# A change to a kernel

A Trainium2 kernel in raw Bass. Each change is traced through the code before it is run; then its result is given, and at the end why.

## The inputs

From the reference program:

~~~python
kernel_name = 'mk_sandwich_d1_jaxref_r8_345f2d'
~~~

The reference program's inputs, by name, type and shape:

~~~text
L0_attn_x: float32 [4, 256, 256]
L0_attn_norm_w: float32 [256]
L0_attn_in_proj_w: float32 [1024, 256]
L0_attn_conv_w: float32 [512, 1, 4]
L0_attn_conv_b: float32 [512]
L0_attn_x_proj_w: float32 [33, 512]
L0_attn_dt_w: float32 [512, 1]
L0_attn_dt_b: float32 [512]
L0_attn_A_log: float32 [512, 16]
L0_attn_D_param: float32 [512]
L0_attn_out_proj_w: float32 [256, 512]
L0_ffn_router_weight: float32 [32, 256]
L0_ffn_e_bias: float32 [32]
L0_ffn_Wg: float32 [32, 176, 256]
L0_ffn_Wu: float32 [32, 176, 256]
L0_ffn_Wd: float32 [32, 256, 176]
L0_ffn_sWg: float32 [352, 256]
L0_ffn_sWu: float32 [352, 256]
L0_ffn_sWd: float32 [256, 352]
~~~

## The kernel

This version passes the check below. Parts that the changes do not touch are left out, as marked.

~~~python
from contextlib import ExitStack
import concourse.bass as bass
import numpy as np
from concourse import mybir
ALU = mybir.AluOpType
ACT = mybir.ActivationFunctionType
AX = mybir.AxisListType
F32 = mybir.dt.float32
F32R = mybir.dt.float32r
BF16 = mybir.dt.bfloat16
P = 128
BATCH, SEQ, D = 4, 256, 256
TOK = BATCH * SEQ
NT = TOK // P
HALF = 512
NH = TOK // HALF
TPH = NT // NH
KD = D // P
DI = 512
NQ = DI // P
NS = 16
KC = 4
NX = 2 * NS + 1
EPS = 1e-5
E, I, SI = 32, 176, 352
NG, TKG, TOPK = 8, 4, 8
GE = E // NG
SCALE = 2.5
NBS = (SI + P - 1) // P
NBE = E * I // P
assert NBE * P == E * I
NB = NBS + NBE
WB = 2 * KD * P + D
RING = 3
assert NBS == RING
LEAD = NH * NBS
TAIL = NB % RING
assert TAIL == 2
CW = 3 * E
GATE_BANK, UP_BANK, CW_BANK = (4, 7), 5, 6
SUM_PLACE = [(0, 0), (0, D), (2, 0), (2, D), (4, 0), (5, 0), (6, 0), (7, 0)]
OFF_NW = 0
OFF_CONV = OFF_NW + KD
OFF_CB = OFF_CONV + NQ * KC
OFF_XP = OFF_CB + NQ
OFF_DTW = OFF_XP + NQ * NX
OFF_DTB = OFF_DTW + NQ
OFF_AL = OFF_DTB + NQ
OFF_DP = OFF_AL + NQ * NS
OFF_RW = OFF_DP + NQ
NPAR = OFF_RW + KD * E
def build(nc, x, w_in, params, w_out, e_bias, w_moe, ident_d, sel_row_d, sel_c_d, sel_cw_d, out):
    with ExitStack() as ctx:
        def sb(name, shape, dt=F32):
            return ctx.enter_context(nc.sbuf_tensor(name, shape, dt))
        def sem(name):
            return ctx.enter_context(nc.semaphore(name))
        x_sb = sb("x_sb", [P, NT, D])
        x1 = sb("x1", [P, NT, D])
        wout = sb("wout", [P, NQ, D])
        par = sb("par", [P, NPAR])
        idn = sb("idn", [P, P])
        eb = sb("eb", [P, E])
        stats = sb("stats", [P, NT, 6])
        mv = sb("mv", [P, NT, 2])
        sd = sb("sd", [P, NT])
        rstd = sb("rstd", [P, NT])
        ssq = sb("ssq", [P, NT])
        rms = sb("rms", [P, NT])
        rrms = sb("rrms", [P, NT])
        a_sb = sb("a_sb", [P, NQ * NS])
        xc = sb("xc", [P, NQ, TOK])
        sz = sb("sz", [P, NQ, TOK])
        ddiag = sb("ddiag", [P, NQ, P])
        selrow = sb("selrow", [NX, P])
        selc = sb("selc", [3 * 2 * NS, NS, P], BF16)
        with ExitStack() as early:
            def sbe(name, shape, dt=F32):
                return early.enter_context(nc.sbuf_tensor(name, shape, dt))
            junk = sbe("junk", [P, D])
            xn = sbe("xn", [P, NT, D])
            cacc = sbe("cacc", [P, 2, TOK])
            gap = 2 * NS // 4 * TOK - (D + NT * D + 2 * TOK)
            sbe("gap", [P, gap])
            xnh = sbe("xnh", [P, KD, TOK], F32R)
            xnl = sbe("xnl", [P, KD, TOK], F32R)
            winh = sbe("winh", [P, KD, 2 * DI], F32R)
            winl = sbe("winl", [P, KD, 2 * DI], F32R)
            win = sbe("win", [P, KD, 2 * DI])
        with ExitStack() as scanning:
            def sbs(name, shape, dt=F32):
                return scanning.enter_context(nc.sbuf_tensor(name, shape, dt))
            bbc = sbs("bbc", [P, NS, TOK])
            xs = sbs("xs", [NX, TOK])
            xdt = sbs("xdt", [P, TOK])
            c3 = sbs("c3", [3 * 2 * NS, TOK], BF16)
            sp_abs = sbs("sp_abs", [P, TOK])
            sp_exp = sbs("sp_exp", [P, TOK])
            sp_w = sbs("sp_w", [P, TOK])
            sp_relu = sbs("sp_relu", [P, TOK])
            dt = sbs("dt", [P, 2, TOK])
            dtu = sbs("dtu", [P, 2, TOK])
            dbu = sbs("dbu", [P, 4, TOK])
            with ExitStack() as splitting:
                cmid = splitting.enter_context(nc.sbuf_tensor("cmid", [2 * NS, TOK], BF16))
                cres = splitting.enter_context(nc.sbuf_tensor("cres", [2 * NS, 2, TOK], F32))
            hs = sbs("hs", [P, 4, TOK])
        xn2 = sb("xn2", [P, NT, D])
        x2 = sb("x2", [P, NT, D])
# ... lines 110 to 128 left out
        ps = ctx.enter_context(nc.psum_tensor("ps", [P, 8, HALF], F32))
        def pair(k):
            return ps[:, 2 * k:2 * k + 2, :].rearrange("p a b -> p (a b)")
        b_scratch = nc.dram_tensor("b_scratch", [NS, TOK], F32, kind="Internal").ap()
        s_x = [sem(f"x_loaded{g}") for g in range(NH)]
        s_par = sem("params_loaded")
        s_id = sem("ident_loaded")
        s_win = sem("w_in_loaded")
        s_wout = sem("w_out_loaded")
        s_sel = sem("selectors_loaded")
# ... lines 139 to 142 left out
        dve_step = sem("dve_step")
        s_var = sem("variance_ready")
        s_sd = sem("deviation_ready")
        s_x1 = sem("x1_ready")
# ... lines 147 to 152 left out
        s_xnl = sem("xn_low_ready")
        s_winh = sem("w_in_high_ready")
        s_winl = sem("w_in_low_ready")
        s_inp = sem("in_proj_done")
        s_tap = sem("first_tap_ready")
# ... lines 158 to 160 left out
        s_xp = sem("x_proj_done")
        s_xs = sem("xs_ready")
        s_dtb = sem("dt_row_broadcast")
        s_xdt = sem("xdt_ready")
        s_c3 = sem("c_parts_ready")
        s_a = sem("a_ready")
        s_ea = sem("exp_a_log_ready")
        s_zero = sem("first_columns_zeroed")
        act_sp = sem("softplus_step")
# ... lines 170 to 201 left out
        s_d = sem("down_done")
        s_sg = sem("silu_gate_ready")
        s_m1 = sem("gated_ready")
        s_h = sem("h_ready")
        s_hh = sem("h_high_ready")
        s_hl = sem("h_low_ready")
        s_wld = [sem(f"expert_weights_loaded{k}") for k in range(RING)]
        s_wh = sem("w_high_ready")
        s_wl = sem("w_low_ready")
        s_acc = sem("sums_copied")
        s_tp3 = sem("sums_transposed")
        s_var4 = sem("variance4_ready")
        s_sd4 = sem("deviation4_ready")
        s_fin = sem("final_ready")
        block = ctx.enter_context(nc.Block())
        @block.sync
        def _(sp):
            xt = x.rearrange("b s d -> (b s) d").rearrange("(t p) d -> p t d", p=P)
            for g in range(NH):
                sp.dma_start(x_sb[:, g * TPH:(g + 1) * TPH, :], xt[:, g * TPH:(g + 1) * TPH, :]).then_inc(s_x[g], 16)
            sp.dma_start(idn[:], ident_d).then_inc(s_id, 16)
            sp.dma_start(par[:], params).then_inc(s_par, 16)
            sp.dma_start(win[:], w_in).then_inc(s_win, 16)
            sp.dma_start(selrow[:], sel_row_d).then_inc(s_sel, 16)
            sp.dma_start(selc[:], sel_c_d).then_inc(s_sel, 16)
            sp.dma_start(wout[:], w_out).then_inc(s_wout, 16)
            sp.dma_start(eb[:], e_bias.rearrange("(a e) -> a e", a=1).to_broadcast([P, E])).then_inc(s_wout, 16)
            sp.wait_ge(s_xs, 1)
            sp.dma_start(b_scratch, xs[0:NS, :]).then_inc(s_bw, 16)
            sp.wait_ge(s_bw, 16)
            for k in range(4):
                if k:
                    sp.wait_ge(s_bbc, 16 * k)
                if k == 2:
                    sp.wait_ge(s_inp, 2 * NQ)
                src = b_scratch[4 * k:4 * k + 4, :].rearrange("(a n) t -> a n t", a=1).to_broadcast([P, 4, TOK])
                sp.dma_start(bbc[:, 4 * k:4 * k + 4, :], src).then_inc(s_bbc, 16)
            sp.wait_ge(s_yz, NQ)
            sp.dma_start(selcw[:], sel_cw_d).then_inc(s_selcw, 16)
            for b in range(RING):
                sp.dma_start(wraw[:, b, :], w_moe[b]).then_inc(s_wld[b], 16)
            with sp.Fori(1, NB // RING) as m:
                for s in range(RING):
                    sp.wait_ge(s_wl, RING * m + (s - RING + 1))
                    sp.dma_start(wraw[:, s, :], w_moe[bass.ds(RING * m + s, 1), :, :].rearrange("a p w -> p (a w)")).then_inc(s_wld[s], 16)
            for b in range(NB - TAIL, NB):
                sp.wait_ge(s_wl, b - RING + 1)
                sp.dma_start(wraw[:, b % RING, :], w_moe[b]).then_inc(s_wld[b % RING], 16)
            ot = out.rearrange("b s d -> (b s) d").rearrange("(t p) d -> p t d", p=P)
            for g in range(NH):
                sp.wait_ge(s_fin, TPH * (g + 1))
                sp.dma_start(ot[:, g * TPH:(g + 1) * TPH, :], xn2[:, g * TPH:(g + 1) * TPH, :]).then_inc(s_out, 16)
            sp.wait_ge(s_out, 16 * NH)
        @block.tensor
        def _(pe):
            pe.wait_ge(s_id, 16)
            for g in range(NH):
                for t in range(g * TPH, (g + 1) * TPH):
                    pe.wait_ge(s_xn, t + 1)
# ... lines 261 to 264 left out
            def in_proj(j):
                slot = (2, 3, 0)[j % 3]
                rows = slice(j * P, (j + 1) * P)
                for h in range(NH):
                    if j == 0:
                        pe.wait_ge(s_xnl, KD * (h + 1))
                    cols = slice(h * HALF, (h + 1) * HALF)
                    for k in range(KD):
                        for n, (w, r) in enumerate(((winh, xnh), (winh, xnl), (winl, xnh))):
                            mm = nc.tensor.matmul(ps[:, 2 * slot + h, :], w[:, k, rows], r[:, k, cols],
                                                  start=(k == 0 and n == 0), stop=(k == KD - 1 and n == 2))
                mm.then_inc(s_inp, 1)
            def x_proj(j):
                pe.wait_ge(s_xc, j + 1)
                for h in range(NH):
                    mm = nc.tensor.matmul(ps[0:NX, 2 + h, :], par[:, OFF_XP + j * NX:OFF_XP + (j + 1) * NX],
                                          xc[:, j, h * HALF:(h + 1) * HALF], start=(j == 0), stop=(j == NQ - 1))
                mm.then_inc(s_xp, 1)
            pe.wait_ge(s_winl, 1)
            pe.wait_ge(s_par, 16)
            for j in range(NQ):
                if j == 3:
                    pe.wait_ge(s_conv, 1)
                in_proj(j)
            for j in range(NQ):
                x_proj(j)
            pe.wait_ge(s_xs, 1)
            pe.wait_ge(s_sel, 32)
            for h in range(NH):
                mm = nc.tensor.matmul(ps[:, 2 + h, :], selrow[:], xs[:, h * HALF:(h + 1) * HALF], start=True, stop=True)
            mm.then_inc(s_dtb, 1)
            for j in range(3):
                pe.wait_ge(s_conv, j + 2)
                in_proj(NQ + j)
            def c_bcast(n, wait):
                pe.wait_ge(*wait)
                for h in range(NH):
                    lhs = selc[:, n, :] if not in_loop(n) else selc[:, bass.ds(n, 1), :].rearrange("p a b -> p (a b)")
                    mm = nc.tensor.matmul(ps[:, 4 + h, :], lhs, c3[:, h * HALF:(h + 1) * HALF], start=True, stop=True)
                mm.then_inc(s_cb, 1)
            def y_start(q):
                pe.wait_ge(s_dd, 1)
                if q > 0:
                    pe.wait_ge(s_yz, q)
                for h in range(NH):
                    nc.tensor.matmul(ps[:, 6 + h, :], ddiag[:, q, :], xc[:, q, h * HALF:(h + 1) * HALF],
                                     start=True, stop=False)
            def y_add(slot, wait, last):
                pe.wait_ge(*wait)
                for h in range(NH):
                    mm = nc.tensor.matmul(ps[:, 6 + h, :], idn[:], hs[:, slot, h * HALF:(h + 1) * HALF],
                                          start=False, stop=last)
                mm.then_inc(s_y, 1)
# ... lines 318 to 342 left out
            def transpose_xf(g):
                for t in range(g * TPH, (g + 1) * TPH):
                    pe.wait_ge(s_xf, t + 1)
                    for k in range(KD):
                        mm = nc.tensor.transpose(ps[:, 2 * k + g, (t % TPH) * P:(t % TPH + 1) * P],
                                                 xn2[:, t, k * P:(k + 1) * P], idn[:])
                mm.then_inc(s_tp2, 1)
            def logits():
                rw = par[:, OFF_RW:OFF_RW + KD * E].rearrange("p (k e) -> p k e", k=KD)
                pe.wait_ge(s_xl, KD * NH)
                for t in range(NT):
                    for k in range(KD):
                        for part in (xfh, xfl):
                            mm = nc.tensor.matmul(ps[:, CW_BANK, t * E:(t + 1) * E],
                                                  part[:, k, t * P:(t + 1) * P].bitcast(F32), rw[:, k, :],
                                                  start=(k == 0 and part is xfh), stop=(k == KD - 1 and part is xfl))
                mm.then_inc(s_lg, 1)
            def transpose_combine(h):
                pe.wait_ge(s_cmb, 1)
                if h:
                    pe.wait_ge(s_cwT, h)
                for t in range(h * TPH, (h + 1) * TPH):
                    mm = nc.tensor.transpose(ps[0:E, CW_BANK, (t % TPH) * P:(t % TPH + 1) * P],
                                             rt[:, 0, t * E:(t + 1) * E], idn[:])
                mm.then_inc(s_cT, 1)
            def three(dst, w_cols, rhs_h, rhs_l, slot, start, stop):
                for n, (w, r) in enumerate(((wh, rhs_h), (wh, rhs_l), (wl, rhs_h))):
                    mm = nc.tensor.matmul(dst, w[:, slot, w_cols], r, start=(start and n == 0), stop=(stop and n == 2),
                                          skip_group_check=True)
                return mm
            def gate_up(half, par2, slot, b, step, first):
                cols = slice(half * HALF, (half + 1) * HALF)
                pe.wait_ge(s_wl, b + 1)
                if not first:
                    pe.wait_ge(s_sg, step - 1)
                for k in range(KD):
                    mm = three(ps[:, GATE_BANK[par2], :], slice(k * P, (k + 1) * P), xfh[:, k, cols], xfl[:, k, cols],
                               slot, k == 0, k == KD - 1)
                mm.then_inc(s_g, 1)
                if not (first and step == 0):
                    pe.wait_ge(s_h, step)
                for k in range(KD):
                    mm = three(ps[:, UP_BANK, :], slice((KD + k) * P, (KD + k + 1) * P), xfh[:, k, cols],
                               xfl[:, k, cols], slot, k == 0, k == KD - 1)
                mm.then_inc(s_u, 1)
            def weigh(half, b):
                lhs = selcw[:, bass.ds(b - NBS, 1), :].rearrange("p a b -> p (a b)") if in_loop(b) else selcw[:, b - NBS, :]
                nc.tensor.matmul(ps[:, CW_BANK, :], lhs, cw3[:, half * HALF:(half + 1) * HALF],
                                 start=True, stop=True).then_inc(s_c, 1)
            def down(half, par2, slot, steps, first, last):
                pe.wait_ge(s_hl, steps)
                for dblk in range(KD):
                    mm = three(ps[:, 2 * dblk + half, :], slice(2 * KD * P + dblk * P, 2 * KD * P + (dblk + 1) * P),
                               hh[:, par2, :], hl[:, par2, :], slot, first, last)
                mm.then_inc(s_d, 1)
            transpose_xf(0)
            pe.wait_ge(s_xl, KD)
            for i in range(LEAD):
                if i == NBS:
                    pe.wait_ge(s_xl, KD * NH)
                gate_up(i // NBS, i % 2, i % NBS, i % NBS, i, i < 2)
                if i == 0:
# ... lines 405 to 415 left out
            with pe.Fori(1, NB // RING) as m:
                for s in range(RING):
                    for half in range(NH):
                        b, step = RING * m + s, 2 * RING * m + (2 * s + half)
                        gate_up(half, half, s, b, step, False)
# ... lines 421 to 423 left out
            def transpose_sums(h):
                pe.wait_ge(s_acc, KD * (h + 1))
                for t in range(h * TPH, (h + 1) * TPH):
                    bank, col = SUM_PLACE[t]
                    for k in range(KD):
                        mm = nc.tensor.transpose(ps[:, bank, col + k * P:col + (k + 1) * P],
                                                 xc[:, k, t * P:(t + 1) * P], idn[:])
                    mm.then_inc(s_tp3, 1)
            first_step = 2 * (NB - TAIL)
            for i in range(2 * TAIL):
                b = NB - TAIL + i % TAIL
                gate_up(i // TAIL, i % 2, b % RING, b, first_step + i, False)
                weigh(i // TAIL, b)
                if i == 0:
                    down(1, 1, (b - 1) % RING, first_step, False, False)
                else:
                    down((i - 1) // TAIL, (i - 1) % 2, (NB - TAIL + (i - 1) % TAIL) % RING, first_step + i, False,
                         (i - 1) % TAIL == TAIL - 1)
            transpose_sums(0)
            down(1, 1, (NB - 1) % RING, 2 * NB, False, True)
            transpose_sums(1)
        @block.scalar
        def _(act):
            act.wait_ge(s_par, 16)
            act.wait_ge(s_win, 16)
            nc.scalar.copy(winh[:], win[:]).then_inc(s_winh, 1)
            nc.scalar.activation(a_sb[:], par[:, OFF_AL:OFF_AL + NQ * NS], ACT.Exp).then_inc(s_ea, 1)
            for g in range(NH):
                ts = slice(g * TPH, (g + 1) * TPH)
                act.wait_ge(s_var, g + 1)
                nc.scalar.activation(sd[:, ts], mv[:, ts, 1], ACT.Sqrt).then_inc(s_sd, 1)
                for t in range(g * TPH, (g + 1) * TPH):
                    act.wait_ge(s_x1, t + 1)
                    if t:
                        act.wait_ge(s_ss, t)
                    nc.scalar.activation(junk[:], x1[:, t, :], ACT.Square, accum_out=ssq[:, t:t + 1]).then_inc(s_ss, 1)
                act.wait_ge(s_ms, g + 1)
                nc.scalar.activation(rms[:, ts], ssq[:, ts], ACT.Sqrt).then_inc(s_rms, 1)
            def first_tap(j):
                slot = (2, 3, 0)[j % 3]
                act.wait_ge(s_inp, j + 1)
                if j >= 2:
                    act.wait_ge(s_xc, j - 1)
                nc.scalar.activation(cacc[:, j % 2, :], pair(slot), ACT.Identity,
                                     scale=par[:, OFF_CONV + j * KC + KC - 1:OFF_CONV + j * KC + KC],
                                     bias=par[:, OFF_CB + j:OFF_CB + j + 1]).then_inc(s_tap, 1)
            def silu_xc(j):
                act.wait_ge(s_conv, j + 1)
                nc.scalar.activation(xc[:, j, :], cacc[:, j % 2, :], ACT.Silu).then_inc(s_xc, 1)
            def silu_z(j):
                act.wait_ge(s_inp, NQ + j + 1)
                nc.scalar.activation(sz[:, j, :], pair((2, 3, 0)[(NQ + j) % 3]), ACT.Silu).then_inc(s_z, 1)
            def softplus(q):
                sc, bi = par[:, OFF_DTW + q:OFF_DTW + q + 1], par[:, OFF_DTB + q:OFF_DTB + q + 1]
                n = 5 * q
                if q:
                    act.wait_ge(s_dt, q)
                row = xdt[:] if q else pair(1)
                nc.scalar.activation(sp_abs[:], row, ACT.Abs, scale=sc, bias=bi).then_inc(act_sp, 1)
                act.wait_ge(act_sp, n + 1)
                nc.scalar.activation(sp_exp[:], sp_abs[:], ACT.Exp, scale=-1.0).then_inc(act_sp, 1)
                nc.scalar.activation(sp_relu[:], row, ACT.Relu, scale=sc, bias=bi).then_inc(act_sp, 1)
                act.wait_ge(act_sp, n + 2)
                nc.scalar.activation(sp_w[:], sp_exp[:], ACT.Identity, bias=1.0).then_inc(act_sp, 1)
                act.wait_ge(act_sp, n + 4)
                nc.scalar.activation(sp_abs[:], sp_w[:], ACT.Ln).then_inc(act_sp, 1)
            first_tap(0)
            first_tap(1)
            silu_xc(0)
            first_tap(2)
            silu_xc(1)
            first_tap(3)
            silu_xc(2)
            silu_xc(3)
            act.wait_ge(s_xp, NQ)
            nc.scalar.copy(xs[:], ps[0:NX, 2:4, :].rearrange("p a b -> p (a b)")).then_inc(s_xs, 1)
            act.wait_ge(s_dtb, 1)
            softplus(0)
            nc.scalar.copy(xdt[:], pair(1)).then_inc(s_xdt, 1)
            for j in range(3):
                silu_z(j)
            def decay(q, n, slot, wait):
                act.wait_ge(*wait)
                dst = pair(slot).rearrange("p (b s) -> p b s", b=BATCH)[:, :, 1:SEQ]
                src = dt[:, q % 2, :].rearrange("p (b s) -> p b s", b=BATCH)[:, :, 1:SEQ]
                sc = a_sb[:, bass.ds(n + NS * q, 1)] if in_loop(n) else a_sb[:, NS * q + n:NS * q + n + 1]
                nc.scalar.activation(dst, src, ACT.Exp, scale=sc).then_inc(s_da, 1)
            act.wait_ge(s_zero, 1)
            act.wait_ge(s_a, 1)
            act.wait_ge(s_xdt, 1)
            for q in range(NQ):
                act.wait_ge(s_dt, q + 1)
                for k in range(4):
                    u = NS * q + k
                    decay(q, k, k % 2, (s_scan, u - 1) if u >= 2 else (s_zero, 1))
                    if k == 1 and q == 0:
                        silu_z(3)
# ... lines 521 to 525 left out
            def w_high(slot, wait_load, wait_down):
                act.wait_ge(s_wld[slot], wait_load)
                if wait_down is not None:
                    act.wait_ge(s_d, wait_down)
                nc.scalar.copy(wh[:, slot, :], wraw[:, slot, :]).then_inc(s_wh, 1)
            def deviation(g, s_v, s_dev):
                ts = slice(g * TPH, (g + 1) * TPH)
                act.wait_ge(s_v, g + 1)
                nc.scalar.activation(sd[:, ts], mv[:, ts, 1], ACT.Sqrt).then_inc(s_dev, 1)
            def x_high(g):
                act.wait_ge(s_tp2, g + 1)
                for k in range(KD):
                    nc.scalar.copy(xfh[:, k, g * HALF:(g + 1) * HALF], ps[:, 2 * k + g, :]).then_inc(s_xh, 1)
            deviation(0, s_var2, s_sd2)
            deviation(0, s_var3, s_sd3)
            w_high(0, 16, None)
            deviation(1, s_var2, s_sd2)
            def act_step(par2, step, first):
                act.wait_ge(s_g, step + 1)
                if not first:
                    act.wait_ge(s_h, step - 1)
                nc.scalar.activation(sg[:, par2, :], ps[:, GATE_BANK[par2], :], ACT.Silu).then_inc(s_sg, 1)
                act.wait_ge(s_h, step + 1)
                if not first:
                    act.wait_ge(s_d, step - 1)
                nc.scalar.copy(hh[:, par2, :], hbuf[:, par2, :]).then_inc(s_hh, 1)
            x_high(0)
            w_high(1, 16, None)
            deviation(1, s_var3, s_sd3)
            w_high(2, 16, None)
            for i in range(LEAD):
                if i == 1:
# ... lines 558 to 562 left out
                if i == LEAD - 2:
                    act.wait_ge(s_cT, 1)
                    nc.scalar.copy(cwT[:, 0:HALF], ps[0:E, CW_BANK, :]).then_inc(s_cwT, 1)
            act.wait_ge(s_cT, 2)
            nc.scalar.copy(cwT[:, HALF:TOK], ps[0:E, CW_BANK, :]).then_inc(s_cwT, 1)
            w_high(0, 32, 2 * RING - 3)
            with act.Fori(1, NB // RING) as m:
                for s in range(RING):
                    act_step(0, 2 * RING * m + 2 * s, False)
                    if s + 1 < RING:
                        w_high(s + 1, 16 * m + 16, 2 * RING * m + (2 * (s + 1) - 3))
                    else:
                        w_high(0, 16 * m + 32, 2 * RING * m + (2 * RING - 3))
                    act_step(1, 2 * RING * m + (2 * s + 1), False)
            w_high((NB - 1) % RING, 16 * ((NB - 1) // RING + 1), 2 * (NB - 1) - 3)
            for i in range(2 * TAIL):
                act_step(i % 2, 2 * (NB - TAIL) + i, False)
                if i == TAIL:
                    act.wait_ge(s_d, 2 * NB - TAIL)
                    for k in range(KD):
                        nc.scalar.copy(xc[:, k, 0:HALF], ps[:, 2 * k, :]).then_inc(s_acc, 1)
            deviation(0, s_var4, s_sd4)
            act.wait_ge(s_d, 2 * NB)
            for k in range(KD):
                nc.scalar.copy(xc[:, k, HALF:TOK], ps[:, 2 * k + 1, :]).then_inc(s_acc, 1)
            deviation(1, s_var4, s_sd4)
        @block.gpsimd
        def _(pool):
            pool.wait_ge(s_winh, 1)
            nc.gpsimd.tensor_tensor(winl[:], win[:], winh[:].bitcast(F32), ALU.subtract).then_inc(s_winl, 1)
            def make_dtu(q):
                pool.wait_ge(s_dt, q + 1)
                if q >= 2:
                    pool.wait_ge(s_dbu, NS * (q - 1))
                nc.gpsimd.tensor_tensor(dtu[:, q % 2, :], dt[:, q % 2, :], xc[:, q, :], ALU.mult).then_inc(s_dtu, 1)
            def dbu_unit(q, n, slot, wait):
                if wait is not None:
                    pool.wait_ge(*wait)
                src = bbc[:, bass.ds(n, 1), :].rearrange("p a b -> p (a b)") if in_loop(n) else bbc[:, n, :]
                nc.gpsimd.tensor_tensor(dbu[:, slot, :], dtu[:, q % 2, :], src, ALU.mult).then_inc(s_dbu, 1)
            for q in range(NQ):
                pool.wait_ge(s_dtu, q + 1)
                if q == 0:
                    pool.wait_ge(s_bbc, 16)
                for k in range(4):
                    u = NS * q + k
                    dbu_unit(q, k, k, (s_scan, u - 3) if u >= 4 else None)
                with pool.Fori(1, 4) as j:
                    if q == 0:
                        pool.wait_ge(s_bbc, 16 * j + 16)
                    for k in range(4):
                        dbu_unit(q, 4 * j + k, k, (s_scan, 4 * j + (NS * q + k - 3)))
                if q + 1 < NQ:
                    make_dtu(q + 1)
            ts = slice(TPH, NT)
            pool.wait_ge(s_n2, 1)
            nc.gpsimd.tensor_tensor(x2[:, ts, :], x_sb[:, ts, :], x1[:, ts, :], ALU.add).then_inc(s_x2, 1)
            for b in range(NBS):
                pool.wait_ge(s_wh, b + 1)
                nc.gpsimd.tensor_tensor(wl[:, b, :], wraw[:, b, :], wh[:, b, :].bitcast(F32),
                                        ALU.subtract).then_inc(s_wl, 1)
            def low(par2, step, first):
                pool.wait_ge(s_hh, step + 1)
                if not first:
                    pool.wait_ge(s_d, step - 1)
                nc.gpsimd.tensor_tensor(hl[:, par2, :], hbuf[:, par2, :], hh[:, par2, :].bitcast(F32),
                                        ALU.subtract).then_inc(s_hl, 1)
            for i in range(LEAD):
                low(i % 2, i, i < 2)
            with pool.Fori(1, NB // RING) as m:
                for i in range(2 * RING):
                    low(i % 2, 2 * RING * m + i, False)
            for i in range(2 * (NB - TAIL), 2 * NB):
                low(i % 2, i, False)
        @block.vector
        def _(dve):
            count = [0]
            def after(ins):
                count[0] += 1
                ins.then_inc(dve_step, 1)
                dve.wait_ge(dve_step, count[0])
            def moments(src, g, s_ready):
                for t in range(g * TPH, (g + 1) * TPH):
                    last = nc.vector.bn_stats(stats[:, t, :], src(t))
                after(last)
                for t in range(g * TPH, (g + 1) * TPH):
                    last = nc.vector.bn_aggr(mv[:, t, :], stats[:, t, :])
                after(last)
                ts = slice(g * TPH, (g + 1) * TPH)
                nc.vector.tensor_scalar(mv[:, ts, 1], mv[:, ts, 1], EPS, None, ALU.add).then_inc(s_ready, 1)
            def inverse(g, s_dev):
                ts = slice(g * TPH, (g + 1) * TPH)
                dve.wait_ge(s_dev, g + 1)
                after(nc.vector.reciprocal(rstd[:, ts], sd[:, ts]))
            def normed(dst, src, t):
                return nc.vector.tensor_scalar(dst, src, mv[:, t, 0:1], rstd[:, t:t + 1], ALU.subtract, ALU.mult)
            for g in range(NH):
                dve.wait_ge(s_x[g], 16)
                moments(lambda t: x_sb[:, t, :], g, s_var)
            dve.wait_ge(s_ea, 1)
            nc.vector.tensor_scalar(a_sb[:], a_sb[:], -1.0, None, ALU.mult).then_inc(s_a, 1)
            for g in range(NH):
                inverse(g, s_sd)
                for t in range(g * TPH, (g + 1) * TPH):
                    normed(x1[:, t, :], x_sb[:, t, :], t).then_inc(s_x1, 1)
                ts = slice(g * TPH, (g + 1) * TPH)
                dve.wait_ge(s_ss, TPH * (g + 1))
                nc.vector.tensor_scalar(ssq[:, ts], ssq[:, ts], 1.0 / D, EPS, ALU.mult, ALU.add).then_inc(s_ms, 1)
                dve.wait_ge(s_rms, g + 1)
                after(nc.vector.reciprocal(rrms[:, ts], rms[:, ts]))
                for t in range(g * TPH, (g + 1) * TPH):
                    nc.vector.tensor_scalar(xn[:, t, :], x1[:, t, :], rrms[:, t:t + 1], None, ALU.mult).then_inc(s_xn, 1)
            for g in range(NH):
                dve.wait_ge(s_tp, g + 1)
                for k in range(KD):
                    cols, nw = slice(g * HALF, (g + 1) * HALF), par[:, OFF_NW + k:OFF_NW + k + 1]
                    nc.vector.tensor_scalar(xnh[:, k, cols], ps[:, 2 * g + k, :], nw, None, ALU.mult).then_inc(s_xnh, 1)
                    dve.wait_ge(s_xnh, KD * g + k + 1)
                    nc.vector.scalar_tensor_tensor(out=xnl[:, k, cols], in0=ps[:, 2 * g + k, :], scalar=nw,
                                                   in1=xnh[:, k, cols].bitcast(F32), op0=ALU.mult,
                                                   op1=ALU.subtract).then_inc(s_xnl, 1)
            for q in range(NQ):
                last = nc.vector.tensor_scalar(ddiag[:, q, :], idn[:], par[:, OFF_DP + q:OFF_DP + q + 1], None, ALU.mult)
            last.then_inc(s_dd, 1)
            for j in range(NQ):
                slot = (2, 3, 0)[j % 3]
                xi = pair(slot).rearrange("p (b s) -> p b s", b=BATCH)
                acc = cacc[:, j % 2, :].rearrange("p (b s) -> p b s", b=BATCH)
                dve.wait_ge(s_tap, j + 1)
                for shift in range(1, KC):
                    w = par[:, OFF_CONV + j * KC + KC - 1 - shift:OFF_CONV + j * KC + KC - shift]
                    ins = nc.vector.scalar_tensor_tensor(out=acc[:, :, shift:SEQ], in0=xi[:, :, 0:SEQ - shift], scalar=w,
                                                         in1=acc[:, :, shift:SEQ], op0=ALU.mult, op1=ALU.add)
                    if shift < KC - 1:
                        after(ins)
                    else:
                        ins.then_inc(s_conv, 1)
            def three_parts(dst, rows, src, mid, res):
                after(nc.vector.tensor_copy(dst[0:rows, :], src))
                after(nc.vector.tensor_tensor(res[:, 0, :], src, dst[0:rows, :], ALU.subtract))
                after(nc.vector.tensor_copy(mid, res[:, 0, :]))
                after(nc.vector.tensor_tensor(res[:, 1, :], res[:, 0, :], mid, ALU.subtract))
                nc.vector.tensor_copy(dst[rows:2 * rows, :], mid)
                return nc.vector.tensor_copy(dst[2 * rows:3 * rows, :], res[:, 1, :])
            dve.wait_ge(s_xs, 1)
            three_parts(c3, 2 * NS, xs[0:2 * NS, :], cmid[:], cres).then_inc(s_c3, 1)
            def make_dt(q):
                dve.wait_ge(act_sp, 5 * q + 5)
                nc.vector.scalar_tensor_tensor(out=sp_w[:], in0=sp_w[:], scalar=1.0, in1=sp_exp[:],
                                               op0=ALU.subtract, op1=ALU.subtract).then_inc(s_cor, 1)
                after(nc.vector.tensor_tensor(sp_relu[:], sp_relu[:], sp_abs[:], ALU.add))
                dve.wait_ge(s_cor, q + 1)
                if q >= 2:
                    dve.wait_ge(s_da, NS * (q - 1))
                    dve.wait_ge(s_dtu, q - 1)
                nc.vector.tensor_tensor(dt[:, q % 2, :], sp_relu[:], sp_w[:], ALU.subtract).then_inc(s_dt, 1)
            def scan(slot2, slot4, u, wait_y):
                dve.wait_ge(s_da, u + 1)
                dve.wait_ge(s_dbu, u + 1)
                if wait_y:
                    dve.wait_ge(s_y, u - 3)
                nc.vector.tensor_tensor_scan(hs[:, slot4, :], pair(slot2), dbu[:, slot4, :], 0.0,
                                             ALU.mult, ALU.add).then_inc(s_scan, 1)
            def times_c(slot4, u1):
                dve.wait_ge(s_scan, u1)
                dve.wait_ge(s_cb, u1)
                nc.vector.tensor_tensor(hs[:, slot4, :], hs[:, slot4, :], pair(2), ALU.mult).then_inc(s_hc, 1)
            def gate_y(q):
                dve.wait_ge(s_y, NS * (q + 1))
                nc.vector.tensor_tensor(sz[:, q, :], pair(3), sz[:, q, :], ALU.mult).then_inc(s_yz, 1)
            make_dt(0)
            dve.wait_ge(s_dt, 1)
            nc.vector.tensor_tensor(dtu[:, 0, :], dt[:, 0, :], xc[:, 0, :], ALU.mult).then_inc(s_dtu, 1)
            dve.wait_ge(s_z, 2)
            dve.wait_ge(s_xdt, 1)
# ... lines 738 to 755 left out
            def resid(t):
                dve.wait_ge(s_o, t + 1)
                return nc.vector.tensor_tensor(x1[:, t, :], ps[:, t, 0:D], x1[:, t, :], ALU.add)
            def sum_moments(g):
                for t in range(g * TPH, (g + 1) * TPH):
                    last = resid(t)
                after(last)
                moments(lambda t: x1[:, t, :], g, s_var2)
            def norm_sum(g):
                inverse(g, s_sd2)
                for t in range(g * TPH, (g + 1) * TPH):
                    last = normed(x1[:, t, :], x1[:, t, :], t)
                return last
            def norm_x2(g):
                inverse(g, s_sd3)
                for t in range(g * TPH, (g + 1) * TPH):
                    normed(xn2[:, t, :], x2[:, t, :], t).then_inc(s_xf, 1)
            sum_moments(0)
            after(norm_sum(0))
            for t in range(TPH):
                last = nc.vector.tensor_tensor(x2[:, t, :], x_sb[:, t, :], x1[:, t, :], ALU.add)
            after(last)
            moments(lambda t: x2[:, t, :], 0, s_var3)
            sum_moments(1)
            norm_x2(0)
            norm_sum(1).then_inc(s_n2, 1)
            dve.wait_ge(s_x2, 1)
            moments(lambda t: x2[:, t, :], 1, s_var3)
            norm_x2(1)
            def x_low(g):
                for k in range(KD):
                    cols = slice(g * HALF, (g + 1) * HALF)
                    dve.wait_ge(s_xh, KD * g + k + 1)
                    nc.vector.tensor_tensor(xfl[:, k, cols], ps[:, 2 * k + g, :], xfh[:, k, cols].bitcast(F32),
                                            ALU.subtract).then_inc(s_xl, 1)
            def w_low(slot, wait_high):
                dve.wait_ge(s_wh, wait_high)
                nc.vector.tensor_tensor(wl[:, slot, :], wraw[:, slot, :], wh[:, slot, :].bitcast(F32),
                                        ALU.subtract).then_inc(s_wl, 1)
            def shared_step(par2, step):
                dve.wait_ge(s_sg, step + 1)
                dve.wait_ge(s_u, step + 1)
                if step >= 2:
                    dve.wait_ge(s_hl, step - 1)
                nc.vector.tensor_tensor(hbuf[:, par2, :], ps[:, UP_BANK, :], sg[:, par2, :], ALU.mult).then_inc(s_h, 1)
            x_low(0)
            shared_step(0, 0)
            x_low(1)
            shared_step(1, 1)
            def r3(a):
                return a.rearrange("p (t e) -> p t e", t=NT)
            def r4(a):
                return a.rearrange("p (t g e) -> p t g e", t=NT, g=NG)
# ... lines 809 to 813 left out
            W = NT * NG
            def v(slot, part):
                return rt[:, slot, part * W:(part + 1) * W].rearrange("p (t g) -> p t g", t=NT)
# ... lines 817 to 834 left out
            shared_step(1, 3)
            after(nc.vector.tensor_scalar(v(2, 0), v(3, 1), float(TKG), None, ALU.is_lt))
            gm = rt[:, 2, 0:W].rearrange("p (t g e) -> p t g e", t=NT, e=1).to_broadcast([P, NT, NG, GE])
            after(nc.vector.tensor_tensor(r4(rt[:, 4, :]), r4(sfc), gm, ALU.mult))
            after(nc.vector.tensor_scalar(rt[:, 4, :], rt[:, 4, :], 0.0, None, ALU.add))
            for t in range(NT):
                last = nc.vector.max(rt[:, 5, t * TOPK:(t + 1) * TOPK], rt[:, 4, t * E:(t + 1) * E])
# ... lines 842 to 846 left out
            after(last)
            after(nc.vector.tensor_scalar(rt[:, 7, :], rt[:, 6, :], -3.0e38, None, ALU.is_equal))
            after(nc.vector.tensor_tensor(rt[:, 7, :], rt[:, 7, :], scores, ALU.mult))
            after(nc.vector.tensor_reduce(rt[:, 5, 0:NT], r3(rt[:, 7, :]), AX.X, ALU.add))
            after(nc.vector.tensor_scalar(rt[:, 5, 0:NT], rt[:, 5, 0:NT], 1e-20, None, ALU.add))
            after(nc.vector.reciprocal(rt[:, 5, NT:2 * NT], rt[:, 5, 0:NT]))
            inv = rt[:, 5, NT:2 * NT].rearrange("p (t e) -> p t e", e=1).to_broadcast([P, NT, E])
            after(nc.vector.tensor_tensor(r3(rt[:, 7, :]), r3(rt[:, 7, :]), inv, ALU.mult))
            nc.vector.tensor_scalar(rt[:, 0, :], rt[:, 7, :], SCALE, None, ALU.mult).then_inc(s_cmb, 1)
            shared_step(0, 4)
            shared_step(1, 5)
# ... lines 858 to 860 left out
            def routed_step(par2, step):
                dve.wait_ge(s_sg, step + 1)
                dve.wait_ge(s_u, step + 1)
                dve.wait_ge(s_h, step - 1)
                nc.vector.tensor_tensor(m1[:, par2, :], ps[:, UP_BANK, :], sg[:, par2, :], ALU.mult).then_inc(s_m1, 1)
                dve.wait_ge(s_m1, step + (1 - LEAD))
                dve.wait_ge(s_c, step + (1 - LEAD))
                dve.wait_ge(s_hl, step - 1)
                nc.vector.tensor_tensor(hbuf[:, par2, :], ps[:, CW_BANK, :], m1[:, par2, :], ALU.mult).then_inc(s_h, 1)
            with dve.Fori(1, NB // RING) as m:
                for s in range(RING):
# ... lines 872 to 877 left out
            def sums(t):
                bank, col = SUM_PLACE[t]
                return ps[:, bank, col:col + D]
            for g in range(NH):
                dve.wait_ge(s_tp3, TPH * (g + 1))
                moments(sums, g, s_var4)
                inverse(g, s_sd4)
                for t in range(g * TPH, (g + 1) * TPH):
# ... lines 886 to 889 left out
def in_loop(n):
    return not isinstance(n, int)
def kernel(**inputs):
# ... lines 893 to 895 left out
    def a(name):
        return np.asarray(inputs["L0_" + name])
    def rows(m, n):
        return m.reshape(n, P, -1).transpose(1, 0, 2)
    params = np.concatenate([
        rows(a("attn_norm_w"), KD).reshape(P, -1),
        rows(a("attn_conv_w").reshape(DI, KC), NQ).reshape(P, -1),
        rows(a("attn_conv_b"), NQ).reshape(P, -1),
        rows(a("attn_x_proj_w").T, NQ).reshape(P, -1),
        rows(a("attn_dt_w"), NQ).reshape(P, -1),
        rows(a("attn_dt_b"), NQ).reshape(P, -1),
        rows(a("attn_A_log"), NQ).reshape(P, -1),
        rows(a("attn_D_param"), NQ).reshape(P, -1),
        rows(a("ffn_router_weight").T, KD).reshape(P, -1),
    ], axis=1)
    pad = np.zeros((NB * P - E * I - SI, D), np.float32)
    def blocks(routed, shared):
        return np.concatenate([shared, pad, routed]).reshape(NB, P, D)
    def stationary(w):
        return w.reshape(NB, P, KD, P).transpose(0, 3, 2, 1).reshape(NB, P, KD * P)
# ... lines 916 to 927 left out
    arrays = {
        "x": a("attn_x"),
        "w_in": rows(a("attn_in_proj_w").T, KD),
        "params": params,
        "w_out": rows(a("attn_out_proj_w").T, NQ),
        "e_bias": a("ffn_e_bias"),
        "w_moe": np.concatenate([gate, up, down], axis=2),
# ... lines 935 to 941 left out
    aps = [nc.dram_tensor(n, v.shape, mybir.dt.from_np(v.dtype), kind="ExternalInput").ap() for n, v in arrays.items()]
    aps.append(nc.dram_tensor("out", (BATCH, SEQ, D), F32, kind="ExternalOutput").ap())
# ... lines 944 to 946 left out
~~~

## The check

Each version is built for the chip and then run in the instruction-level simulator with its race detector on. The run must end, and the outputs must be finite and agree with the reference within bounds. A version can fail by a data race, a semaphore race, a deadlock, NaN or inf, wrong values, a read of memory that it has not written, or a refusal by the build. The simulator fills memory that was never written with NaN and refuses most reads of bytes that still belong to an earlier tile. The race detector takes semaphore waits and drains, with what follows from them, as order. Queue order serves between TensorE's matmuls and transposes, except in the row-tile case below; on another engine it does not order a compute instruction's write after an earlier compute instruction's read, whatever the distance. It also counts as data races, when nothing orders them, two engines on one PSUM bank and 32-partition quadrant, reads included; two matmuls from different row tiles of one tiling mode into one bank and quadrant; and two Pool instructions in which different Q7 cores both read or both write the same 16 partitions, the cores being counted from each operand's start partition. A wait on an engine's compute instruction covers its earlier compute instructions. Most reads of SBUF or PSUM bytes last written under another tensor's name are refused, padding included.

## Change 1, to the kernel above

~~~diff
--- before.py
+++ after.py
@@ -80,13 +80,13 @@
             junk = sbe("junk", [P, D])
             xn = sbe("xn", [P, NT, D])
             cacc = sbe("cacc", [P, 2, TOK])
-            gap = 2 * NS // 4 * TOK - (D + NT * D + 2 * TOK)
+            win = sbe("win", [P, KD, 2 * DI])
+            gap = 2 * NS // 4 * TOK - (D + NT * D + 2 * TOK + KD * 2 * DI)
             sbe("gap", [P, gap])
             xnh = sbe("xnh", [P, KD, TOK], F32R)
             xnl = sbe("xnl", [P, KD, TOK], F32R)
             winh = sbe("winh", [P, KD, 2 * DI], F32R)
             winl = sbe("winl", [P, KD, 2 * DI], F32R)
-            win = sbe("win", [P, KD, 2 * DI])
         with ExitStack() as scanning:
             def sbs(name, shape, dt=F32):
                 return scanning.enter_context(nc.sbuf_tensor(name, shape, dt))
@@ -219,9 +219,9 @@
             xt = x.rearrange("b s d -> (b s) d").rearrange("(t p) d -> p t d", p=P)
             for g in range(NH):
                 sp.dma_start(x_sb[:, g * TPH:(g + 1) * TPH, :], xt[:, g * TPH:(g + 1) * TPH, :]).then_inc(s_x[g], 16)
+            sp.dma_start(win[:], w_in).then_inc(s_win, 16)
             sp.dma_start(idn[:], ident_d).then_inc(s_id, 16)
             sp.dma_start(par[:], params).then_inc(s_par, 16)
-            sp.dma_start(win[:], w_in).then_inc(s_win, 16)
             sp.dma_start(selrow[:], sel_row_d).then_inc(s_sel, 16)
             sp.dma_start(selc[:], sel_c_d).then_inc(s_sel, 16)
             sp.dma_start(wout[:], w_out).then_inc(s_wout, 16)
@@ -229,6 +229,7 @@
             sp.wait_ge(s_xs, 1)
             sp.dma_start(b_scratch, xs[0:NS, :]).then_inc(s_bw, 16)
             sp.wait_ge(s_bw, 16)
+            sp.wait_ge(s_winl, 2)
             for k in range(4):
                 if k:
                     sp.wait_ge(s_bbc, 16 * k)
@@ -293,6 +294,7 @@
             for h in range(NH):
                 mm = nc.tensor.matmul(ps[:, 2 + h, :], selrow[:], xs[:, h * HALF:(h + 1) * HALF], start=True, stop=True)
             mm.then_inc(s_dtb, 1)
+            pe.wait_ge(s_winl, 2)
             for j in range(3):
                 pe.wait_ge(s_conv, j + 2)
                 in_proj(NQ + j)
@@ -444,10 +446,6 @@
             transpose_sums(1)
         @block.scalar
         def _(act):
-            act.wait_ge(s_par, 16)
-            act.wait_ge(s_win, 16)
-            nc.scalar.copy(winh[:], win[:]).then_inc(s_winh, 1)
-            nc.scalar.activation(a_sb[:], par[:, OFF_AL:OFF_AL + NQ * NS], ACT.Exp).then_inc(s_ea, 1)
             for g in range(NH):
                 ts = slice(g * TPH, (g + 1) * TPH)
                 act.wait_ge(s_var, g + 1)
@@ -459,6 +457,9 @@
                     nc.scalar.activation(junk[:], x1[:, t, :], ACT.Square, accum_out=ssq[:, t:t + 1]).then_inc(s_ss, 1)
                 act.wait_ge(s_ms, g + 1)
                 nc.scalar.activation(rms[:, ts], ssq[:, ts], ACT.Sqrt).then_inc(s_rms, 1)
+                act.wait_ge(s_win, 16)
+                nc.scalar.copy(winh[:, :, g * DI:(g + 1) * DI], win[:, :, g * DI:(g + 1) * DI]).then_inc(s_winh, 1)
+            act.wait_ge(s_par, 16)
             def first_tap(j):
                 slot = (2, 3, 0)[j % 3]
                 act.wait_ge(s_inp, j + 1)
@@ -497,6 +498,7 @@
             silu_xc(3)
             act.wait_ge(s_xp, NQ)
             nc.scalar.copy(xs[:], ps[0:NX, 2:4, :].rearrange("p a b -> p (a b)")).then_inc(s_xs, 1)
+            nc.scalar.activation(a_sb[:], par[:, OFF_AL:OFF_AL + NQ * NS], ACT.Exp).then_inc(s_ea, 1)
             act.wait_ge(s_dtb, 1)
             softplus(0)
             nc.scalar.copy(xdt[:], pair(1)).then_inc(s_xdt, 1)
@@ -588,8 +590,11 @@
             deviation(1, s_var4, s_sd4)
         @block.gpsimd
         def _(pool):
-            pool.wait_ge(s_winh, 1)
-            nc.gpsimd.tensor_tensor(winl[:], win[:], winh[:].bitcast(F32), ALU.subtract).then_inc(s_winl, 1)
+            for g in range(2):
+                rows = slice(g * DI, (g + 1) * DI)
+                pool.wait_ge(s_winh, g + 1)
+                nc.gpsimd.tensor_tensor(winl[:, :, rows], win[:, :, rows], winh[:, :, rows].bitcast(F32),
+                                        ALU.subtract).then_inc(s_winl, 1)
             def make_dtu(q):
                 pool.wait_ge(s_dt, q + 1)
                 if q >= 2:
@@ -656,15 +661,11 @@
                 after(nc.vector.reciprocal(rstd[:, ts], sd[:, ts]))
             def normed(dst, src, t):
                 return nc.vector.tensor_scalar(dst, src, mv[:, t, 0:1], rstd[:, t:t + 1], ALU.subtract, ALU.mult)
-            for g in range(NH):
-                dve.wait_ge(s_x[g], 16)
-                moments(lambda t: x_sb[:, t, :], g, s_var)
-            dve.wait_ge(s_ea, 1)
-            nc.vector.tensor_scalar(a_sb[:], a_sb[:], -1.0, None, ALU.mult).then_inc(s_a, 1)
-            for g in range(NH):
+            def layernorm_x(g):
                 inverse(g, s_sd)
                 for t in range(g * TPH, (g + 1) * TPH):
                     normed(x1[:, t, :], x_sb[:, t, :], t).then_inc(s_x1, 1)
+            def rms_norm(g):
                 ts = slice(g * TPH, (g + 1) * TPH)
                 dve.wait_ge(s_ss, TPH * (g + 1))
                 nc.vector.tensor_scalar(ssq[:, ts], ssq[:, ts], 1.0 / D, EPS, ALU.mult, ALU.add).then_inc(s_ms, 1)
@@ -672,7 +673,8 @@
                 after(nc.vector.reciprocal(rrms[:, ts], rms[:, ts]))
                 for t in range(g * TPH, (g + 1) * TPH):
                     nc.vector.tensor_scalar(xn[:, t, :], x1[:, t, :], rrms[:, t:t + 1], None, ALU.mult).then_inc(s_xn, 1)
-            for g in range(NH):
+            def xn_parts(g):
+                dve.wait_ge(s_par, 16)
                 dve.wait_ge(s_tp, g + 1)
                 for k in range(KD):
                     cols, nw = slice(g * HALF, (g + 1) * HALF), par[:, OFF_NW + k:OFF_NW + k + 1]
@@ -681,6 +683,16 @@
                     nc.vector.scalar_tensor_tensor(out=xnl[:, k, cols], in0=ps[:, 2 * g + k, :], scalar=nw,
                                                    in1=xnh[:, k, cols].bitcast(F32), op0=ALU.mult,
                                                    op1=ALU.subtract).then_inc(s_xnl, 1)
+            dve.wait_ge(s_x[0], 16)
+            moments(lambda t: x_sb[:, t, :], 0, s_var)
+            layernorm_x(0)
+            dve.wait_ge(s_x[1], 16)
+            moments(lambda t: x_sb[:, t, :], 1, s_var)
+            rms_norm(0)
+            layernorm_x(1)
+            xn_parts(0)
+            rms_norm(1)
+            xn_parts(1)
             for q in range(NQ):
                 last = nc.vector.tensor_scalar(ddiag[:, q, :], idn[:], par[:, OFF_DP + q:OFF_DP + q + 1], None, ALU.mult)
             last.then_inc(s_dd, 1)
@@ -704,7 +716,8 @@
                 after(nc.vector.tensor_tensor(res[:, 1, :], res[:, 0, :], mid, ALU.subtract))
                 nc.vector.tensor_copy(dst[rows:2 * rows, :], mid)
                 return nc.vector.tensor_copy(dst[2 * rows:3 * rows, :], res[:, 1, :])
-            dve.wait_ge(s_xs, 1)
+            dve.wait_ge(s_ea, 1)
+            nc.vector.tensor_scalar(a_sb[:], a_sb[:], -1.0, None, ALU.mult).then_inc(s_a, 1)
             three_parts(c3, 2 * NS, xs[0:2 * NS, :], cmid[:], cres).then_inc(s_c3, 1)
             def make_dt(q):
                 dve.wait_ge(act_sp, 5 * q + 5)
~~~

### Trace

1. Hunks in order.
- Allocation: `win` moves from the end of `early` to just after `cacc`; `gap` shrinks by `KD * 2 * DI`.
- Sync: the `win` load moves ahead of `idn` and `par`; `sp.wait_ge(s_winl, 2)` is added before the `bbc` loads.
- PE: `pe.wait_ge(s_winl, 2)` before `in_proj(4..6)`.
- ACT: the opening `s_par` and `s_win` waits, the whole `winh` copy and the Exp go; a half copy of `winh` per g follows each rms Sqrt; `s_par` wait after the loop; the Exp into `a_sb` follows the `xs` copy.
- Pool: `winl` is made in two halves, waiting `s_winh` 1 and 2.
- DVE: the prologue is reordered; `xn_parts` gains an `s_par` wait; the `a_sb` negation moves before `three_parts`; the `s_ea` wait replaces the `s_xs` wait.

2. Layout, in 4-byte elements from the start of `early`: junk 0–256, xn 256–2304, cacc 2304–4352, win 4352–6400, gap 8192 − 6400 = 1792 (positive), xnh 8192–10240, xnl to 12288, winh to 14336, winl to 16384. The four split tensors keep their offsets and `early` shrinks by 2048. `bbc` covers 0–16384, 4096 per chunk k, so `win` now lies under chunk 1.

3. Can a `bbc` load overwrite `win` while it is read? The readers are two ACT copies and two Pool subtracts. Pool waits `s_winh` g+1, so `s_winl` = 2 covers all four, and sync waits for it before chunk 0. Chunks 2 and 3 (xnh to winl) still wait `s_inp` ≥ 8. The area after `bbc` (xs, xdt) no longer overlays any early tensor. Closed by `sp.wait_ge(s_winl, 2)`.

4. `winh`/`winl` halves. `in_proj(j)` reads columns j·128 to (j+1)·128: j = 0..3 lies in 0–512, half 0. `pe.wait_ge(s_winl, 1)` now means half 0 of `winl`, which follows `s_winh` 1. The writes of half 1 touch columns 512–1024, which are disjoint. j = 4..6 follows the new wait for 2; `in_proj(7)` is in left-out lines. `s_winh` and `s_winl` each have a single incrementing engine. The two Pool instructions start at partition 0, so each core keeps its own partitions, and their outputs are disjoint. The operands are 3-D SBUF slices of the same dtypes as before.

5. Deadlock in the new order? DVE: moments(0) gives s_var 1; ACT Sqrt gives s_sd 1; layernorm_x(0) gives s_x1 1–4; ACT squares give s_ss 4; moments(1) gives s_var 2; rms_norm(0) gives s_ms 1, ACT s_rms 1, then s_xn 1–4. ACT copies half 0, then Sqrt g=1 gives s_sd 2; layernorm_x(1) gives s_x1 5–8; xn_parts(0) waits s_tp 1, which needs s_xn only up to 4; rms_norm(1) and xn_parts(1) follow. Later, s_ea needs s_xp 4, which needs s_xc 4 and hence s_conv 4, whose increments DVE issues before its `s_ea` wait. No cycle.

6. `mv` and `stats` under the reorder: moments(1) writes t = 4..7 while ACT and layernorm_x(0) read t = 0..3. Disjoint. `mv[:, ts, 0]` is covered by the `after` on `bn_aggr`.

7. Removed waits. ACT reads `par` first in `first_tap`, after the moved `s_par` wait. DVE formerly got `par` through `s_ea`; `xn_parts` now waits itself, ahead of `ddiag` and the taps. `idn` reaches DVE through `s_tp`, behind `pe.wait_ge(s_id, 16)`. `three_parts` reads `xs`: the Exp follows the `xs` copy on ACT, and a wait covers earlier instructions, so `s_ea` 1 includes it. The decay still waits `s_a` 1.

8. PSUM in `xn_parts`. The DVE reads `ps[:, 2 * g + k, :]`: g = 0 reads banks 0 and 1, g = 1 banks 2 and 3. The PE transposes are in left-out lines 261–264; by the reads, group 1 must land in banks 2 and 3, so transposes of group 1 do not meet xn_parts(0). That holds as before.

9. Does `in_proj(0)` write a bank that is still in use? slot = 2, so banks 4 and 5, waiting `s_xnl` 2 then 4. `in_proj(1)` uses banks 6 and 7, and `in_proj(2)` banks 0 and 1, after PE has seen `s_xnl` 4. All DVE reads of banks 0–3 are covered. `x_proj` into banks 2 and 3 comes later still.

10. `ssq`, `rms`, `rrms`, `xn`. DVE rms_norm(0) rewrites `ssq[:, 0:4]` after s_ss 4; ACT squares for g = 1 write columns 4–7. `junk` writes chain on `s_ss`. PE reads `xn` t = 0..3 while rms_norm(1) writes 4..7. All disjoint or waited.

11. Neighbours of the added ACT instructions. The half copy has no operand in common with the rms Sqrt before it or the `sd` Sqrt after it. The Exp reads `par` and writes `a_sb` for the first time; DVE negates it after `s_ea`. It reads no PSUM, so PE's selrow matmul into banks 2 and 3, gated by `s_xs` on the copy itself, is unaffected.

12. Overlays of scanning tensors on early ones that lost order? `c3`, `cmid`, `cres`, `sp_*`, `dt` all lie above 16384, beyond the shortened `early`. Before the change `xs` and `xdt` overlaid `win`; now nothing is under them. Chunk 0 over junk, xn and part of `cacc`: `s_xs` follows `s_xp` 4, hence `s_xc` 4 and `s_conv` 4, and the transposes precede on PE. The `cacc` tail in chunk 1 is covered likewise.

13. Semaphore ordering. `s_winh`: two ACT increments with Pool waits at 1 and 2. `s_winl`: two Pool increments, with PE waiting for 1. Could the second Pool instruction supply the first increment? The Trainium skill ("GPSIMD Engine Reference") states that an instruction completes when all eight cores are done, and that consecutive instructions are no barrier between cores. Each core still does its share of the first before the second, so the second cannot finish on all cores first. `s_win` keeps one DMA, and waiting twice for 16 is harmless. `s_x[g]` are separate semaphores.

14. DVE same-engine hazards created by the reorder. `rstd[:, 4:8]` and `rrms` writes are followed by `after`. `normed` writes `x1` t = 4..7 straight after `xn` writes reading `x1` t = 0..3, disjoint. rms_norm(1) reads `x1` 4..7 after s_ss 8, which follows s_x1 8. The negation precedes a copy into `c3`, with nothing shared. Values are unchanged, since the arithmetic is the same.

15. No fault was found. The riskiest new access is the `bbc` chunk 1 load over the relocated `win`, closed by `sp.wait_ge(s_winl, 2)`; next are the reads of the upper `winl` half, closed by `pe.wait_ge(s_winl, 2)`, and the `xs` read, closed by `dve.wait_ge(s_ea, 1)`. The version is expected to pass.

Verdict before the run: it passes the check (chance of passing: 85 in 100).

### Result

The version passed the check.

## Why change 1 passed

A near version failed with a data race:

~~~text
RaceCondition: Single-core race (core 0)
WRITE(xs) without proper synchronization with prior op READ(win) which is Pool instruction #7, but this WRITE is only synchronized with Pool instructions through #6.
Prior Instruction I-1684 :  PL TensorTensor wait:S[w_in_high_ready]>=2 out=[dt.float32r@winl_set+512:[[2048, 128], [1024, 2], [1, 512]]] in=[dt.float32@win_set+512:[[2048, 128], [1024, 2], [1, 512]], dt.float32@winh_set+512:[[2048, 128], [1024, 2], [1, 512]]] op=AluOpType.subtract  update:S[w_in_low_ready]++1
[cut]
~~~

From that version to this one:

~~~diff
--- before.py
+++ after.py
@@ -81,5 +81,6 @@
             xn = sbe("xn", [P, NT, D])
             cacc = sbe("cacc", [P, 2, TOK])
-            gap = 2 * NS // 4 * TOK - (D + NT * D + 2 * TOK)
+            win = sbe("win", [P, KD, 2 * DI])
+            gap = 2 * NS // 4 * TOK - (D + NT * D + 2 * TOK + KD * 2 * DI)
             sbe("gap", [P, gap])
             xnh = sbe("xnh", [P, KD, TOK], F32R)
@@ -87,5 +88,4 @@
             winh = sbe("winh", [P, KD, 2 * DI], F32R)
             winl = sbe("winl", [P, KD, 2 * DI], F32R)
-            win = sbe("win", [P, KD, 2 * DI])
         with ExitStack() as scanning:
             def sbs(name, shape, dt=F32):
@@ -230,4 +230,5 @@
             sp.dma_start(b_scratch, xs[0:NS, :]).then_inc(s_bw, 16)
             sp.wait_ge(s_bw, 16)
+            sp.wait_ge(s_winl, 2)
             for k in range(4):
                 if k:
~~~

The change splits `winl` into two Pool subtracts, and the second one (`pool.wait_ge(s_winh, g + 1)` with g = 1) reads `win` late. `pe.wait_ge(s_winl, 1)` now covers only the first half. The deciding rule comes from the code: the `scanning` tensors reuse the bytes of `early`, so every later writer of those bytes must be ordered after all earlier reads and writes of them.

In the near version `win` stayed last in `early`, at elements 16384 to 18432, above `bbc` and under `xs`. The copy `nc.scalar.copy(xs[:], ps[0:NX, 2:4, :]...)` follows `s_xp`, which carries only `s_winl` 1. The message names that pair: `WRITE(xs)` against `READ(win)` in I-1684, the subtract with `wait:S[w_in_high_ready]>=2`. The original kernel had a single subtract, so `pe.wait_ge(s_winl, 1)` ordered `xs` after every read of `win`.

This version moves `win` to elements 4352 to 6400, under `bbc` chunk 1 (4096 to 8192), and `gap` shrinks to 1792, so `xnh` still starts at 8192. `xs` no longer lies over any `early` tensor. The first later writer of those bytes is the chunk 1 load, and `sp.wait_ge(s_winl, 2)` holds it until both subtracts, and through `s_winh` both ACT copies, have finished. No run shown has the move without that wait. The result comes from the simulator and settles nothing about the chip.

The trace in hindsight. Steps 2 and 3 decided it: `win` lands under `bbc` chunk 1 and `sp.wait_ge(s_winl, 2)` covers all four readers. Step 12 noted that `xs` and `xdt` no longer lie over `win`, the overlap behind the near version's message. One detail of step 14 is false: `normed` does not write `x1` t = 4..7 straight after the `xn` writes, since `layernorm_x(1)` first runs `inverse`, whose reciprocal into `rstd` and `after` wait stand between them; the ranges are disjoint, so the conclusion stands. Step 4 (`in_proj(7)`) and step 8 (transpose banks) rested on left-out lines, as did what steps 5 and 7 took `s_tp` to follow. The pass settles, for the simulator only, those doubts and the `s_winl` ordering question of step 13.

To carry over. When one instruction that reads an SBUF tensor is split into halves with separate increments, list every tensor of a later scope that reuses those bytes and check that its first writer waits for the final count, not the old count of 1.
